# A change to a kernel

A Trainium2 kernel in Tile for eight cores. Each change is traced through the code before it is run; then its result is given, and at the end why.

## The inputs

From the reference program:

~~~python
kernel_name = 'mk_adj_preln_d2_adj_r2_860890'
~~~

The reference program's inputs, by name, type and shape, before any split over the cores:

~~~text
x: bfloat16 [2048, 256]
adj: bfloat16 [2048, 2048]
L0_gnn_W: bfloat16 [256, 256]
L0_gnn_attn_l: bfloat16 [256, 1]
L0_gnn_attn_r: bfloat16 [256, 1]
L1_gnn_W1: bfloat16 [256, 64]
L1_gnn_W2: bfloat16 [64, 64]
L1_gnn_W3: bfloat16 [256, 64]
L1_gnn_U1: bfloat16 [2, 256, 256]
L1_gnn_U2: bfloat16 [2, 256, 256]
L1_gnn_U3: bfloat16 [2, 256, 256]
L1_gnn_gamma: bfloat16 [256]
L1_gnn_beta: bfloat16 [256]
~~~

## The kernel

This version passes the check below.

~~~python
import math
import numpy as np
import concourse.bass as bass
from concourse import mybir
from concourse.masks import make_identity
AF = mybir.ActivationFunctionType
OP = mybir.AluOpType
AX = mybir.AxisListType
ET = mybir.EngineType
bf = mybir.dt.bfloat16
f32 = mybir.dt.float32
N_BIS = 8
RANGE = math.log(20480.0)
W = 258
def input_shard_spec():
    eight = ("core_a", "core_b", "hbm")
    return {"x": (eight, None), "adj": (eight, None)}
def kernel(tc, ins, outs):
    nc = tc.nc
    V, S, G, T = nc.vector, nc.scalar, nc.gpsimd, nc.tensor
    S.preload_act_table_set("natural_log_exp_and_others")
    with (
        tc.sbuf_pool(name="p", bufs=1) as p,
        tc.sbuf_pool(name="w2", bufs=2) as w2,
        tc.psum_pool(name="pb", bufs=1) as pb,
        tc.psum_pool(name="pa", bufs=2) as pa,
    ):
        def mk(shape, dt, name):
            return p.tile(shape, dt, name=name)
        turn = [0]
        def big(shape, dt=f32):
            u = turn[0]
            turn[0] = (u + 1) % 3
            return pb.tile(shape, dt, name="big%d" % u, offset=4096 * u)
        def single(u):
            return [pb.tile([128, 512], f32, name="f%d%d" % (u, k), offset=4096 * u + 2048 * k) for k in range(2)]
        def sm(shape, dt=f32):
            return pa.tile(shape, dt, name="sm")
        as_, aall = mk([128, 4], f32, "as_"), mk([128, 8, 4], f32, "aall")
        hs, hall = mk([128, 2, W], bf, "hs"), mk([128, 8, 2, W], bf, "hall")
        xs, xall = mk([128, 2, W], bf, "xs"), mk([128, 8, 2, W], bf, "xall")
        xas, xaall = mk([128, 2, W], bf, "xas"), mk([128, 8, 2, W], bf, "xaall")
        ks = [mk([64, 256], bf, "ks%d" % s) for s in range(2)]
        kall = [mk([128, 8, 256], bf, "kall%d" % s) for s in range(2)]
        fbs, fball = mk([128, 2, 512], bf, "fbs"), mk([128, 8, 2, 512], bf, "fball")
        css, csall = mk([128, 16], f32, "css"), mk([128, 16], f32, "csall")
        os_, oall = mk([128, 2, 256], bf, "os_"), mk([128, 8, 2, 256], bf, "oall")
        shared = [t[:] for t in (aall, hall, xall, xaall, csall)] + [fball[:, :, 0], fball[:, :, 1], oall[:, :, 0], oall[:, :, 1]] + [k[0:64] for k in kall]
        with (
            tc.manual_schedule(engines={ET.PE, ET.DVE, ET.Activation, ET.Pool}),
            tc.collective(replica_groups=[list(range(8))], shared_outs=shared, sems=11) as cc,
        ):
            sems = list(cc.sems)
            def gather(dst, src):
                waits.append(send(dst, src))
                wait()
            waits = []
            def wait():
                cc.wait_inc(*waits[0][:2], acquire=[waits[0][2]])
                waits.pop(0)
            def send(dst, src):
                sem = sems.pop(0)
                d = dst.rearrange("p r a b -> p r (a b)") if len(dst.shape) == 4 else dst
                s = src.rearrange("p a b -> p (a b)") if len(src.shape) == 3 else src
                n = cc.remote_dma_broadcast_einops(d, s, remote_sem=sem, repeat="R p f -> S p R f")
                return sem, n, dst
            x = mk([128, 2, 256], bf, "x")
            adj = mk([128, 2, 2048], bf, "adj")
            Ws = mk([128, 2, 256], bf, "Ws")
            alr = mk([128, 2, 2], bf, "alr")
            W1, W3 = mk([128, 2, 64], bf, "W1"), mk([128, 2, 64], bf, "W3")
            Wm2 = mk([64, 64], bf, "Wm2")
            gam, bet = mk([128, 256], bf, "gam"), mk([128, 256], bf, "bet")
            U = [mk([128, 2, 2, 256], bf, "U%d" % k) for k in range(3)]
            ld = nc.sync.dma_start
            ld(out=x[:], in_=ins["x"].rearrange("(t p) d -> p t d", p=128))
            ld(out=Ws[:], in_=ins["L0_gnn_W"].rearrange("(b p) o -> p b o", p=128))
            for k, nm in enumerate(("L0_gnn_attn_l", "L0_gnn_attn_r")):
                ld(out=alr[:, :, k:k + 1], in_=ins[nm].rearrange("(b p) o -> p b o", p=128))
            for t in range(2):
                ld(out=adj[:, t, :], in_=ins["adj"][t * 128:(t + 1) * 128, :])
            ld(out=W1[:], in_=ins["L1_gnn_W1"].rearrange("(b p) o -> p b o", p=128))
            ld(out=Wm2[:], in_=ins["L1_gnn_W2"][:, :])
            ld(out=W3[:], in_=ins["L1_gnn_W3"].rearrange("(b p) o -> p b o", p=128))
            TT = range(2)
            dum = mk([128, 512], bf, "dum")
            V.memset(dum[:], 0.0)
            idf = mk([128, 128], f32, "idf")
            idb = mk([128, 128], bf, "idb")
            idh = mk([128, N_BIS, 128], bf, "idh")
            make_identity(nc, idf[:])
            V.tensor_copy(idb[:], idf[:])
            one = mk([128, 1], bf, "one")
            neg = mk([128, 1], bf, "neg")
            sg = mk([128, 4], bf, "sg")
            kq_ = [mk([128, 4], f32, "kq%d" % k) for k in TT]
            eps = mk([128, 1], f32, "eps")
            mid = mk([128, 1], f32, "mid")
            G.memset(eps[:], 1e-5)
            G.memset(mid[:], -0.5 * RANGE)
            G.memset(one[:], 1.0)
            G.memset(neg[:], -1.0)
            for b in (sg, *kq_, as_):
                G.memset(b[:], 0.0)
            for b in (hs, xs, xas):
                G.memset(b[:, :, 256:258], 1.0)
            qT = [mk([128, 256], bf, "qT%d" % s) for s in range(2)]
            xm1 = mk([128, 2, 256], f32, "xm1")
            G.tensor_scalar(xm1[:], x[:], 1.0, None, OP.subtract)
            G.memset(kall[0][64:128], 0.0)
            G.memset(kall[0][64:65], 1.0)
            for q in qT:
                G.memset(q[64:128], 0.0)
            def warm(k, small=False):
                if k:
                    ps = sm([128, 512]) if small else big([128, 512])
                    for _ in range(k):
                        T.matmul(ps[:], lhsT=dum[:, 0:128], rhs=dum[:], start=True, stop=True)
            fill = []
            post = []
            def slot(k):
                for _ in range(k):
                    if post:
                        post.pop(0)()
                    if fill:
                        fill.pop(0)()
            def flush():
                while fill or post:
                    slot(1)
            WARM = (7, 19, 4, 0, 0, 0, 5, 3)
            warm(WARM[6])
            mv0 = mk([128, 2, 2], f32, "mv0")
            st0 = mk([128, 2, 6], f32, "st0")
            tmp0 = mk([128, 2, 256], f32, "tmp0")
            h0 = mk([128, 2, 256], bf, "h0")
            rs0 = mk([128, 2], f32, "rs0")
            WT = mk([128, 2, 256], bf, "WT")
            Wa = mk([128, 2, 2], bf, "Wa")
            h0T = mk([128, 2, 256], bf, "h0T")
            V.bn_stats(st0[:, 0, :], x[:, 0, :])
            V.bn_stats(st0[:, 1, :], x[:, 1, :])
            V.bn_aggr(mv0[:, 0, :], st0[:, 0, :])
            V.bn_aggr(mv0[:, 1, :], st0[:, 1, :])
            S.activation(rs0[:], mv0[:, :, 1], AF.Ln, bias=eps[:])
            S.activation(rs0[:], rs0[:], AF.Exp, scale=-0.5)
            psw = sm([128, 2, 2, 128], bf)
            for t in range(2):
                for b in range(2):
                    T.transpose(psw[:, b, t, :], Ws[:, t, b * 128:(b + 1) * 128], idb[:])
            warm(WARM[7])
            S.activation(WT[:], psw[:].rearrange("p b t i -> p b (t i)"), AF.Copy)
            for t in range(2):
                V.tensor_scalar(tmp0[:, t, :], x[:, t, :], mv0[:, t, 0:1], 0.0, OP.subtract, OP.max)
            pw = sm([128, 2, 2])
            for b in range(2):
                for o in range(2):
                    T.matmul(pw[:, b, :], lhsT=WT[:, o, b * 128:(b + 1) * 128], rhs=alr[:, o, :], start=o == 0, stop=o == 1)
            S.activation(Wa[:], pw[:], AF.Copy)
            ph0 = sm([128, 2, 2, 128], bf)
            for t in range(2):
                V.tensor_scalar(h0[:, t, :], tmp0[:, t, :], rs0[:, t:t + 1], None, OP.mult)
                for b in range(2):
                    T.transpose(ph0[:, b, t, :], h0[:, t, b * 128:(b + 1) * 128], idb[:])
            V.tensor_copy(h0T[:], ph0[:].rearrange("p b t i -> p b (t i)"))
            pab = big([128, 2, 512])
            pa2 = sm([128, 2])
            ph = big([128, 2, 512])
            for b in range(2):
                T.matmul(pab[:, 1, 0:256], lhsT=Wa[:, b, 1:2].to_broadcast([128, 128]), rhs=h0T[:, b, :], start=b == 0, stop=b == 1)
            for t in range(2):
                for b in range(2):
                    T.matmul(pa2[:, t:t + 1], lhsT=h0T[:, b, t * 128:(t + 1) * 128], rhs=Wa[:, b, 1:2], start=b == 0, stop=b == 1)
            V.tensor_reduce(as_[:, 2:3], pab[:, 1, 0:256], AX.X, OP.max)
            V.tensor_copy(as_[:, 0:2], pa2[:])
            waits.append(send(aall[:], as_[:]))
            for t in range(2):
                for b in range(2):
                    T.matmul(ph[:, t, 0:256], lhsT=h0T[:, b, t * 128:(t + 1) * 128], rhs=Ws[:, b, :], start=b == 0, stop=b == 1)
            V.tensor_copy(hs[:, 0, 0:256], ph[:, 0, 0:256])
            S.activation(hs[:, 1, 0:256], ph[:, 1, 0:256], AF.Copy)
            waits.append(send(hall[:], hs[:]))
            for k in range(3):
                G.dma_start(out=U[k][:], in_=ins["L1_gnn_U%d" % (k + 1)].rearrange("s (b p) o -> p s b o", p=128))
            G.dma_start(out=gam[:], in_=ins["L1_gnn_gamma"][:].partition_broadcast(128))
            G.dma_start(out=bet[:], in_=ins["L1_gnn_beta"][:].partition_broadcast(128))
            wait()
            for b in range(2):
                T.matmul(pab[:, 0, 0:256], lhsT=Wa[:, b, 0:1].to_broadcast([128, 128]), rhs=h0T[:, b, :], start=b == 0, stop=b == 1)
            a1b = mk([128, 256], f32, "a1b")
            S.activation(a1b[:], pab[:, 0, 0:256], AF.Copy)
            adjT = mk([128, 16, 256], bf, "adjT")
            psT = [None, None]
            def adjtr(g, t):
                if t == 0:
                    psT[g] = big([128, 8, 256], bf)
                for k in range(8):
                    j = 8 * g + k
                    T.transpose(psT[g][:, k, t * 128:(t + 1) * 128], adj[:, t, j * 128:(j + 1) * 128], idb[:])
            adjtr(0, 0)
            adjtr(0, 1)
            def adjev(q, eng):
                src = psT[q // 2][:, 4 * (q % 2):4 * (q % 2) + 4, :]
                if eng is V:
                    V.tensor_copy(adjT[:, 4 * q:4 * q + 4, :], src)
                else:
                    S.activation(adjT[:, 4 * q:4 * q + 4, :], src, AF.Copy)
            W1T = mk([64, 2, 128], bf, "W1T")
            W12 = mk([128, 2, 64], bf, "W12")
            psq = sm([64, 2, 128], bf)
            for b in range(2):
                T.transpose(psq[:, b, :], W1[:, b, :], idb[:])
            adjev(0, S)
            S.activation(W1T[:], psq[:], AF.Copy)
            a2x = mk([128, 1], f32, "a2x")
            bj = mk([128, 8, 2], f32, "bj")
            sp = mk([128, 256], f32, "sp")
            rj, F2 = mk([128, 16], f32, "rj"), mk([128, 16], f32, "F2")
            E2 = mk([128, 256], bf, "E2")
            V.tensor_reduce(a2x[:], aall[:, :, 2], AX.X, OP.max)
            V.tensor_scalar(sp[:], a1b[:], a2x[:], 0.0, OP.add, OP.max)
            V.tensor_scalar(bj[:], aall[:, :, 0:2], a2x[:], None, OP.subtract)
            S.activation(E2[:], sp[:], AF.Exp, scale=-0.8)
            bjf = bj[:].rearrange("p a b -> p (a b)")
            S.activation(rj[:], bjf, AF.Exp, scale=0.8)
            S.activation(F2[:], bjf, AF.Exp, scale=0.2)
            t13 = mk([128, 4, 256], bf, "t13")
            for j in (14, 15):
                G.tensor_scalar(t13[:, j - 12, :], E2[:], rj[:, j:j + 1], F2[:, j:j + 1], OP.max, OP.mult)
            wait()
            adjev(1, S)
            adjtr(1, 0)
            adjtr(1, 1)
            warm(WARM[0])
            pwq = sm([128, 2, 64])
            for b in range(2):
                T.matmul(pwq[:, b, :], lhsT=W1T[:, b, :], rhs=Wm2[:], start=True, stop=True)
            pcs = sm([128, 16])
            for j in range(16):
                for t in range(2):
                    T.matmul(pcs[:, j:j + 1], lhsT=adj[:, t, j * 128:(j + 1) * 128], rhs=one[:], start=t == 0, stop=t == 1)
            adjev(2, S)
            adjev(3, S)
            S.activation(W12[:], pwq[:], AF.Copy)
            S.activation(css[:], pcs[:], AF.Copy)
            mu = [mk([128, 16, 2, 66], bf, "mu%d" % t) for t in TT]
            sem = sems.pop(0)
            n = cc.remote_dma_broadcast_einops(csall[:], css[:], remote_sem=sem, rearrange="R p (S f) -> S p (R f)")
            cc.wait_inc(sem, n, acquire=[csall[:]])
            for n in range(N_BIS):
                G.tensor_scalar(idh[:, n, :], idf[:], 2.0 ** -(n + 2), None, OP.mult)
            for b in mu:
                G.memset(b[:, :, :, 64:66], 1.0)
            G.memset(kall[1][64:128], 0.0)
            G.memset(kall[1][64:65], 1.0)
            po = [sm([128, 257]) for t in range(2)]
            t4 = mk([128, 16, 256], bf, "t4")
            t1 = [None] * 4
            def l0a(g):
                if g == 3:
                    t1[g] = t13
                else:
                    t1[g] = w2.tile([128, 4, 256], bf, name="t1")
                for k in range(4 if g < 3 else 2):
                    j = 4 * g + k
                    V.tensor_scalar(t1[g][:, k, :], E2[:], rj[:, j:j + 1], F2[:, j:j + 1], OP.max, OP.mult)
            def l0b(g, a, b):
                V.tensor_tensor(t4[:, 4 * g + a:4 * g + b, :], t1[g][:, a:b, :], adjT[:, 4 * g + a:4 * g + b, :], OP.mult)
            l0a(0)
            for g in range(4):
                if g < 3:
                    l0a(g + 1)
                js = range(4 * g, 4 * g + 4)
                if g < 3:
                    l0b(g, 0, 4)
                    order = [(j, t) for j in js for t in TT]
                else:
                    l0b(g, 0, 2)
                    l0b(g, 2, 4)
                    order = [(j, t) for t in TT for j in js]
                for j, t in order:
                    T.matmul(po[t][:], lhsT=t4[:, j, t * 128:(t + 1) * 128], rhs=hall[:, j // 2, j % 2, 0:257], start=j == 0, stop=j == 15)
            prs = sm([128, 2])
            for t in TT:
                for j in range(16):
                    T.matmul(prs[:, t:t + 1], lhsT=adjT[:, j, t * 128:(t + 1) * 128], rhs=one[:], start=j == 0, stop=j == 15)
            warm(WARM[1])
            x1 = mk([128, 2, 256], f32, "x1")
            rd = mk([128, 2], f32, "rd")
            mv1 = mk([128, 2, 2], f32, "mv1")
            st1 = mk([128, 2, 6], f32, "st1")
            rs1 = mk([128, 2], f32, "rs1")
            xT = mk([128, 2, 256], bf, "xT")
            ez = mk([128, 2, 256], f32, "ez")
            rl = mk([128, 2, 256], f32, "rl")
            for t in TT:
                V.tensor_scalar(rd[:, t:t + 1], po[t][:, 256:257], 1e-9, None, OP.add)
            V.reciprocal(rd[:], rd[:])
            for t in TT:
                S.activation(ez[:, t, :], po[t][:, 0:256], AF.Exp, scale=rd[:, t:t + 1])
            V.scalar_tensor_tensor(rl[:, 1, :], po[1][:, 0:256], rd[:, 1:2], xm1[:, 1, :], OP.mult, OP.add)
            S.activation(rl[:, 0, :], po[0][:, 0:256], AF.Relu, scale=rd[:, 0:1])
            V.scalar_tensor_tensor(ez[:, 0, :], ez[:, 0, :], 1.0, xm1[:, 0, :], OP.min, OP.add)
            V.tensor_tensor(rl[:, 1, :], rl[:, 1, :], xm1[:, 1, :], OP.max)
            V.tensor_tensor(x1[:, 0, :], ez[:, 0, :], rl[:, 0, :], OP.add)
            V.bn_stats(st1[:, 0, :], x1[:, 0, :])
            V.scalar_tensor_tensor(x1[:, 1, :], ez[:, 1, :], 1.0, rl[:, 1, :], OP.min, OP.add)
            V.bn_aggr(mv1[:, 0, :], st1[:, 0, :])
            V.bn_stats(st1[:, 1, :], x1[:, 1, :])
            V.bn_aggr(mv1[:, 1, :], st1[:, 1, :])
            for t in TT:
                S.activation(rs1[:, t:t + 1], mv1[:, t, 1:2], AF.Ln, bias=eps[:])
                S.activation(rs1[:, t:t + 1], rs1[:, t:t + 1], AF.Exp, scale=-0.5)
            for t in TT:
                V.tensor_scalar(ez[:, t, :], x1[:, t, :], mv1[:, t, 0:1], 0.0, OP.subtract, OP.max)
                V.tensor_scalar(xs[:, t, 0:256], ez[:, t, :], rs1[:, t:t + 1], None, OP.mult)
            def xtr(src, dst, t):
                ps = big([128, 2, 128], bf)
                for b in range(2):
                    T.transpose(ps[:, b, :], src[:, t, b * 128:(b + 1) * 128], idb[:])
                if t:
                    V.tensor_copy(dst[:, :, t * 128:(t + 1) * 128], ps[:])
                else:
                    S.activation(dst[:, :, t * 128:(t + 1) * 128], ps[:], AF.Copy)
            def kproj(s, xt, t, pk):
                for b in range(2):
                    T.matmul(pk[:, t, 0:128], lhsT=W3[:, b, :], rhs=xt[:, b, t * 128:(t + 1) * 128], start=b == 0, stop=b == 1)
            def kev(s, t, pk):
                if t:
                    V.tensor_copy(ks[s][:, 128:256], pk[:, 1, 0:128])
                else:
                    S.activation(ks[s][:, 0:128], pk[:, 0, 0:128], AF.Copy)
            def qproj(s, xt):
                pq = big([64, 256])
                for b in range(2):
                    T.matmul(pq[:], lhsT=W12[:, b, :], rhs=xt[:, b, :], start=b == 0, stop=b == 1)
                S.activation(qT[s][0:64], pq[:], AF.Copy)
            pk = big([64, 2, 512])
            xtr(xs, xT, 0)
            warm(2, True)
            xtr(xs, xT, 1)
            kproj(0, xT, 0, pk)
            kev(0, 0, pk)
            warm(2, True)
            kproj(0, xT, 1, pk)
            kev(0, 1, pk)
            qproj(0, xT)
            warm(WARM[2])
            waits.append(send(kall[0][0:64], ks[0][:]))
            waits.append(send(xall[:], xs[:]))
            wait()
            wait()
            rc = mk([128, 2, 2], f32, "rc")
            cs = mk([128, 2], f32, "cs")
            V.tensor_reduce(cs[:], csall[:].rearrange("p (r f) -> p f r", r=8), AX.X, OP.add)
            for t in TT:
                V.tensor_scalar(rc[:, t, 0:1], prs[:, t:t + 1], 1.0, 1e-12, OP.add, OP.max)
                V.tensor_scalar(rc[:, t, 1:2], cs[:, t:t + 1], 1.0, 1e-12, OP.add, OP.max)
            V.reciprocal(rc[:], rc[:])
            x1b = mk([128, 2, 256], f32, "x1b")
            G.tensor_tensor(x1b[:], x1[:], bet[:, None, :].to_broadcast([128, 2, 256]), OP.add)
            eT = mk([128, 2, 16, 128], bf, "eT")
            lg = mk([128, 2, 1024], bf, "lg")
            fm = [mk([128, 16, 128], bf, "mf%d" % t) for t in TT]
            me = [mk([128, 16, 128], bf, "me%d" % t) for t in TT]
            def attend(s, xx, early, finish):
                nm = "a%d" % s
                q = qT[s]
                kf = kall[s][:].rearrange("p r i -> p (r i)")
                nmx = mk([128, 2], bf, nm + "nmx")
                mx = mk([128, 2, 2], f32, nm + "mx")
                nc9 = mk([128, 2], f32, nm + "nc9")
                F = mk([128, 4], f32, nm + "F")
                turn[0] = 0
                def row(t, c):
                    ps = big([128, 1024])
                    for h in range(2):
                        T.matmul(ps[:, h * 512:(h + 1) * 512], lhsT=q[:, t * 128:(t + 1) * 128], rhs=kf[:, c * 1024 + h * 512:c * 1024 + (h + 1) * 512], start=True, stop=True)
                    return ps
                def fold(o):
                    for a, b in ((lg[:, 0, 0:512], lg[:, 0, 512:1024]), (lg[:, 1, 0:512], lg[:, 1, 512:1024]), (lg[:, 0, 0:512], lg[:, 1, 0:512])):
                        V.tensor_tensor(a, a, b, OP.max)
                    V.tensor_reduce(o, lg[:, 0, 0:512], AX.X, OP.max, negate=True)
                def ev(c, ps):
                    S.activation(lg[:, c, :], ps[:], AF.Copy)
                def negmax():
                    V.tensor_scalar(nmx[:, 0:1], mx[:, 0, 0:1], mx[:, 0, 1:2], -1.0, OP.max, OP.mult)
                def bcmax(t):
                    ps = sm([128, 128])
                    T.matmul(ps[:], lhsT=nmx[:, t:t + 1].to_broadcast([128, 128]), rhs=idb[:], start=True, stop=True)
                    return ps
                def expT(t, c):
                    ps = big([128, 8, 128])
                    for k in range(8):
                        j = 8 * c + k
                        T.matmul(ps[:, k, :], lhsT=kf[:, j * 128:(j + 1) * 128], rhs=q[:, t * 128:(t + 1) * 128], start=True, stop=True)
                    S.activation(eT[:, t, 8 * c:8 * c + 8, :], ps[:], AF.Exp)
                ps00, ps01, ps10 = row(0, 0), row(0, 1), row(1, 0)
                V.tensor_reduce(mx[:, 0, 0:1], ps00[:], AX.X, OP.max)
                ev(0, ps10)
                ps11 = row(1, 1)
                V.tensor_reduce(mx[:, 0, 1:2], ps01[:], AX.X, OP.max)
                ev(1, ps11)
                negmax()
                warm(WARM[3 + s], True)
                slot(FILL0[0])
                pn = bcmax(0)
                S.activation(q[64:65, 0:128], pn[64:65, :], AF.Copy)
                expT(0, 0)
                expT(0, 1)
                fold(nmx[:, 1:2])
                slot(FILL0[1])
                pn = bcmax(1)
                slot(FILL0[2])
                def uni(t, c):
                    V.tensor_scalar(mu[t][:, 8 * c:8 * c + 8, :, 0:64], eT[:, t, 8 * c:8 * c + 8, :].rearrange("p j (h i) -> p j h i", h=2), math.exp(-0.5 * RANGE), None, OP.is_ge)
                def sl(h):
                    return slice(64 * h, 64 * h + 64)
                def fmm(t, h, m, w):
                    for j in range(16):
                        T.matmul(dg[2 * t + h][:, 0:w], lhsT=eT[:, t, j, :], rhs=m[:, j, 0:w], start=j == 0, stop=j == 15)
                def uf(t):
                    for h in TT:
                        fmm(t, h, mu[t][:, :, h, :], 65)
                V.tensor_copy(q[64:65, 128:256], pn[64:65, :])
                uni(0, 0)
                uni(0, 1)
                expT(1, 0)
                expT(1, 1)
                (f0, f1), (k0, k1), (f2, f3) = single(2), single(0), single(1)
                dg = [f0, f1, f2, f3]
                kb = [k0, k1]
                slot(FILL0[3])
                uf(0)
                slot(FILL0[4])
                tbs = [None] * 4
                tbf = [None] * 2
                pend = []
                def upd(i, n):
                    t, h = i // 2, i % 2
                    if n == 1 and h == 0:
                        V.tensor_scalar(nc9[:, t:t + 1], dg[i][:, 64:65], -0.9, None, OP.mult)
                    junk = w2.tile([128, 64], f32, name="junk")
                    V.tensor_tensor_reduce(junk[sl(h)], dg[i][sl(h), 0:64], idf[sl(h), sl(h)], 1.0, 0.0, OP.mult, OP.add, F[sl(h), i:i + 1])
                    ident = idh[:, n - 1, sl(h)]
                    o = kb[h][:, t * 64:t * 64 + 64]
                    if n > 1:
                        lk = kq_[(n - 1) % 2][:, i:i + 1].bitcast(bf)[:, 1:2]
                        T.matmul(o, lhsT=lk.to_broadcast([128, 128]), rhs=idb[:, sl(h)], start=True, stop=False)
                    if n == N_BIS:
                        T.matmul(o, lhsT=neg[:].to_broadcast([128, 128]), rhs=ident, start=False, stop=False)
                    S.activation(sg[sl(h), i:i + 1], F[sl(h), i:i + 1], AF.Sign, bias=nc9[sl(h), t:t + 1])
                    drain()
                    T.matmul(o, lhsT=sg[:, i:i + 1].to_broadcast([128, 128]), rhs=ident, start=n == 1, stop=True)
                    if n < N_BIS:
                        tbs[i] = w2.tile([128, 64], bf, name="tb%d" % i)
                        d = tbs[i][:]
                    else:
                        if h == 0:
                            tbf[t] = w2.tile([128, 128], bf, name="tbf%d" % t)
                        d = tbf[t][:, sl(h)]
                    def tail():
                        S.activation(d, o, AF.Exp, scale=RANGE, bias=mid[:])
                        if n < N_BIS:
                            k = kq_[n % 2]
                            S.activation(k[sl(h), i:i + 1], sg[sl(h), i:i + 1], AF.Identity, scale=2.0 ** -(n + 1), bias=kq_[1 - n % 2][sl(h), i:i + 1] if n > 1 else 0.0)
                    pend.append(tail)
                def drain():
                    while pend:
                        pend.pop(0)()
                def mask(i, n):
                    t, h = i // 2, i % 2
                    m = w2.tile([128, 16, 64], bf, name="m%d" % i)
                    V.tensor_tensor(m[:], eT[:, t, :, sl(h)], tbs[i][:, None, :].to_broadcast([128, 16, 64]), OP.is_ge)
                    fmm(t, h, m, 64)
                upd(0, 1)
                uni(1, 0)
                upd(1, 1)
                drain()
                uni(1, 1)
                uf(1)
                for n in range(2, N_BIS + 1):
                    if s == 0 and n == 5:
                        flush()
                        wait()
                        wait()
                        step2_fills()
                    mask(0, n)
                    if n == 2:
                        upd(2, 1)
                    upd(3, n - 1)
                    slot(FILL(n, 0))
                    mask(1, n)
                    upd(0, n)
                    slot(FILL(n, 1))
                    mask(2, n)
                    upd(1, n)
                    slot(FILL(n, 2))
                    mask(3, n)
                    upd(2, n)
                    slot(FILL(n, 3))
                ap = [None, None]
                def fmask(t, a, b):
                    V.tensor_tensor(fm[t][:, a:b, :], eT[:, t, a:b, :], tbf[t][:, None, :].to_broadcast([128, b - a, 128]), OP.is_ge)
                def fmul(t, a, b, eng=V):
                    eng.tensor_tensor(me[t][:, a:b, :], fm[t][:, a:b, :], eT[:, t, a:b, :], OP.mult)
                def fagg(t, a, b, last=False):
                    if a == 0:
                        ap[t] = big([128, 257])
                    for j in range(a, b):
                        T.matmul(ap[t][:], lhsT=me[t][:, j, :], rhs=xx[:, j // 2, j % 2, 0:257], start=j == 0, stop=last and j == b - 1)
                fmask(0, 0, 8)
                upd(3, N_BIS)
                drain()
                slot(2) if s == 0 else flush()
                fmul(0, 0, 8)
                fagg(0, 0, 8)
                fmask(0, 8, 16)
                fmul(0, 13, 16, G)
                slot(1)
                fmul(0, 8, 13)
                fagg(0, 8, 13)
                fagg(0, 13, 16, True)
                fmask(1, 8, 16)
                fmul(1, 12, 16, G)
                fmask(1, 0, 8)
                slot(1)
                early(ap, 0)
                fmul(1, 0, 8)
                fagg(1, 0, 8)
                early(ap, 1)
                early(ap, 2)
                fmul(1, 8, 12)
                fagg(1, 12, 16)
                fagg(1, 8, 12, True)
                early(ap, 3)
                finish(ap)
            ZA = mk([128, 2, 256], f32, "ZA")
            ee = mk([128, 2, 512], f32, "ee")
            xfT = mk([128, 2, 256], bf, "xfT")
            st = {}
            def smooth0(b, j):
                if j == 0:
                    st["ps"] = sm([128, 256])
                ps = st["ps"]
                if j < 16:
                    T.matmul(ps[:], lhsT=xall[:, j // 2, j % 2, b * 128:(b + 1) * 128], rhs=adjT[:, j, :], start=j == 0, stop=False)
                else:
                    T.matmul(ps[:], lhsT=idb[:], rhs=xT[:, b, :], start=False, stop=True)
                    post.append(lambda: S.activation(xfT[:, b, :], ps[:], AF.Copy))
            def uprod(t):
                ps = sm([128, 512])
                for k in TT:
                    for b in TT:
                        T.matmul(ps[:, k * 256:(k + 1) * 256], lhsT=xfT[:, b, t * 128:(t + 1) * 128], rhs=U[k][:, 1, b, :], start=b == 0, stop=b == 1)
                def ev(k):
                    S.activation(fbs[:, t, k * 256:(k + 1) * 256], ps[:, k * 256:(k + 1) * 256], AF.Copy, scale=rc[:, t, k:k + 1])
                    if k:
                        waits.append(send(fball[:, :, t], fbs[:, t]))
                for k in TT:
                    post.append(lambda k=k: ev(k))
            def smooth1(t, j):
                if j == 0:
                    st["ps"] = sm([128, 512])
                ps = st["ps"]
                if j < 16:
                    u, r = j // 8, j % 8
                    T.matmul(ps[:], lhsT=adjT[:, 2 * r + u, t * 128:(t + 1) * 128], rhs=fball[:, r, u, :], start=j == 0, stop=False)
                elif j < 18:
                    for b in TT:
                        k = j - 16
                        T.matmul(ps[:, k * 256:(k + 1) * 256], lhsT=xfT[:, b, t * 128:(t + 1) * 128], rhs=U[k][:, 0, b, :], start=False, stop=False)
                else:
                    T.matmul(ps[:], lhsT=idb[:], rhs=fbs[:, t, :], start=False, stop=True)
                    def ev(k):
                        c = slice(k * 256, (k + 1) * 256)
                        S.activation(ee[:, t, c], ps[:, c], AF.Copy, scale=rc[:, t, k:k + 1])
                        if k:
                            G.tensor_tensor(ee[:, t, 0:256], ee[:, t, 0:256], ee[:, t, c], OP.add)
                    for k in TT:
                        post.append(lambda k=k: ev(k))
            def zadd(t):
                G.tensor_tensor(ZA[:, t, :], ZA[:, t, :], ee[:, t, 0:256], OP.add)
            def skip():
                pass
            def z0(t):
                ps = sm([128, 256])
                T.matmul(ps[:], lhsT=idb[:], rhs=xs[:, t, 0:256], start=True, stop=False)
                for b in TT:
                    T.matmul(ps[:], lhsT=xaT[:, b, t * 128:(t + 1) * 128], rhs=U[2][:, 0, b, :], start=False, stop=b == 1)
                post.append(lambda: S.activation(ZA[:, t, :], ps[:], AF.Copy))
            def vstep(t):
                ps = big([128, 256])
                for b in range(2):
                    T.matmul(ps[:], lhsT=xaT[:, b, t * 128:(t + 1) * 128], rhs=U[2][:, 1, b, :], start=b == 0, stop=b == 1)
                S.activation(xas[:, t, 0:256], ps[:], AF.Copy)
            rr = mk([128, 2], f32, "rr")
            xaT = mk([128, 2, 256], bf, "xaT")
            dgr = mk([128, 2, 128], bf, "dgr")
            def xnorm(ap, t, then=None):
                V.reciprocal(rr[:, t:t + 1], ap[t][:, 256:257])
                S.activation(xas[:, t, 0:256], ap[t][:, 0:256], AF.Copy)
                if then:
                    then()
                V.tensor_scalar(dgr[:, t, :], idb[:], rr[:, t:t + 1], None, OP.mult)
                ps = big([128, 2, 128])
                for b in range(2):
                    T.matmul(ps[:, b, :], lhsT=xas[:, t, b * 128:(b + 1) * 128], rhs=dgr[:, t, :], start=True, stop=True)
                if t:
                    V.tensor_copy(xaT[:, :, 128:256], ps[:])
                else:
                    S.activation(xaT[:, :, 0:128], ps[:], AF.Copy)
            def early0(ap, k):
                if k == 1:
                    xnorm(ap, 0)
            GAP = (2, 2, 0, 0)
            def finish0(ap):
                pk = big([64, 2, 512])
                kproj(1, xaT, 0, pk)
                slot(GAP[0])
                xnorm(ap, 1, lambda: kev(1, 0, pk))
                slot(GAP[1])
                kproj(1, xaT, 1, pk)
                kev(1, 1, pk)
                qproj(1, xaT)
            FILL, FILL0 = lambda n, k: 2 if n < 4 else 1, (8, 3, 4, 4, 4)
            fill.extend(lambda b=b, j=j: smooth0(b, j) for b in TT for j in range(17))
            fill.append(skip)
            fill.extend(lambda t=t: uprod(t) for t in TT)
            fill.append(skip)
            def step2_fills():
                fill.extend(lambda t=t, j=j: smooth1(t, j) for t in TT for j in range(19))
                fill.extend([skip, skip])
                fill.extend(lambda t=t: zadd(t) for t in TT)
            attend(0, xall, early0, finish0)
            waits.append(send(kall[1][0:64], ks[1][:]))
            for t in TT:
                vstep(t)
            waits.append(send(xaall[:], xas[:]))
            fill[:0] = [lambda t=t: z0(t) for t in TT]
            wait()
            wait()
            slot(GAP[3])
            FILL, FILL0 = lambda n, k: 1, (4, 2, 1, 2, 2)
            mv = mk([128, 2, 2], f32, "mv2")
            stt = mk([128, 2, 6], f32, "st2")
            rs = mk([128, 2], f32, "rs2")
            def zstat(ap, t, k):
                if k == 0:
                    V.reciprocal(rr[:, t:t + 1], ap[t][:, 256:257])
                if k == 1:
                    V.scalar_tensor_tensor(ZA[:, t, :], ap[t][:, 0:256], rr[:, t:t + 1], ZA[:, t, :], OP.mult, OP.add)
                if k == 2:
                    V.bn_stats(stt[:, t, :], ZA[:, t, :])
                if k == 3:
                    V.bn_aggr(mv[:, t, :], stt[:, t, :])
                    S.activation(rs[:, t:t + 1], mv[:, t, 1:2], AF.Ln, bias=eps[:])
                    S.activation(rs[:, t:t + 1], rs[:, t:t + 1], AF.Exp, scale=-0.5)
            def fin(t):
                V.scalar_tensor_tensor(ez[:, t, :], ZA[:, t, :], mv[:, t, 0:1], gam[:], OP.subtract, OP.mult)
                V.scalar_tensor_tensor(os_[:, t, :], ez[:, t, :], rs[:, t:t + 1], x1b[:, t, :], OP.mult, OP.add)
            def early1(ap, k):
                zstat(ap, 0, k)
                if k == 3:
                    fin(0)
                    waits.append(send(oall[:, :, 0], os_[:, 0]))
            def finish1(ap):
                for k in range(4):
                    zstat(ap, 1, k)
                fin(1)
            attend(1, xaall, early1, finish1)
            waits.append(send(oall[:, :, 1], os_[:, 1]))
            wait()
            wait()
        ov = outs[0].rearrange("(r t p) d -> p r t d", p=128, t=2)
        for t, eng in enumerate((nc.sync, nc.scalar)):
            eng.dma_start(out=ov[:, :, t], in_=oall[:, :, t])
~~~

## The check

Each version is built for the chip and then run in the instruction-level simulator with its race detector on. The run must end, and the outputs must be finite and agree with the reference within bounds. A version can fail by a data race, a semaphore race, a deadlock, NaN or inf, wrong values, a read of memory that it has not written, or a refusal by the build. The simulator fills memory that was never written with NaN and refuses most reads of bytes that still belong to an earlier tile. Tile gives a tile its slot at its first write; tiles of one tag take their slots in the order in which the code first writes them, while other ready work may be reordered; a deadlock over slots is found when the kernel is built.

## Change 1, to the kernel above

~~~diff
--- before.py
+++ after.py
@@ -511,19 +511,18 @@
                 fmask(0, 0, 8)
                 upd(3, N_BIS)
                 drain()
-                slot(2) if s == 0 else flush()
+                if s:
+                    flush()
                 fmul(0, 0, 8)
                 fagg(0, 0, 8)
                 fmask(0, 8, 16)
                 fmul(0, 13, 16, G)
-                slot(1)
                 fmul(0, 8, 13)
                 fagg(0, 8, 13)
                 fagg(0, 13, 16, True)
                 fmask(1, 8, 16)
                 fmul(1, 12, 16, G)
                 fmask(1, 0, 8)
-                slot(1)
                 early(ap, 0)
                 fmul(1, 0, 8)
                 fagg(1, 0, 8)
@@ -547,17 +546,17 @@
                 else:
                     T.matmul(ps[:], lhsT=idb[:], rhs=xT[:, b, :], start=False, stop=True)
                     post.append(lambda: S.activation(xfT[:, b, :], ps[:], AF.Copy))
-            def uprod(t):
-                ps = sm([128, 512])
-                for k in TT:
-                    for b in TT:
-                        T.matmul(ps[:, k * 256:(k + 1) * 256], lhsT=xfT[:, b, t * 128:(t + 1) * 128], rhs=U[k][:, 1, b, :], start=b == 0, stop=b == 1)
-                def ev(k):
+            def uprod(t, k):
+                if k == 0:
+                    st["ps"] = sm([128, 512])
+                ps = st["ps"]
+                for b in TT:
+                    T.matmul(ps[:, k * 256:(k + 1) * 256], lhsT=xfT[:, b, t * 128:(t + 1) * 128], rhs=U[k][:, 1, b, :], start=b == 0, stop=b == 1)
+                def ev():
                     S.activation(fbs[:, t, k * 256:(k + 1) * 256], ps[:, k * 256:(k + 1) * 256], AF.Copy, scale=rc[:, t, k:k + 1])
                     if k:
                         waits.append(send(fball[:, :, t], fbs[:, t]))
-                for k in TT:
-                    post.append(lambda k=k: ev(k))
+                post.append(ev)
             def smooth1(t, j):
                 if j == 0:
                     st["ps"] = sm([128, 512])
@@ -612,7 +611,7 @@
             def early0(ap, k):
                 if k == 1:
                     xnorm(ap, 0)
-            GAP = (2, 2, 0, 0)
+            GAP = (1, 2, 0, 0)
             def finish0(ap):
                 pk = big([64, 2, 512])
                 kproj(1, xaT, 0, pk)
@@ -622,11 +621,10 @@
                 kproj(1, xaT, 1, pk)
                 kev(1, 1, pk)
                 qproj(1, xaT)
-            FILL, FILL0 = lambda n, k: 2 if n < 4 else 1, (8, 3, 4, 4, 4)
+            FILL, FILL0 = lambda n, k: 2 if n < 3 or n == 3 and k < 3 else 1, (7, 3, 4, 4, 4)
             fill.extend(lambda b=b, j=j: smooth0(b, j) for b in TT for j in range(17))
             fill.append(skip)
-            fill.extend(lambda t=t: uprod(t) for t in TT)
-            fill.append(skip)
+            fill.extend(lambda t=t, k=k: uprod(t, k) for t in TT for k in TT)
             def step2_fills():
                 fill.extend(lambda t=t, j=j: smooth1(t, j) for t in TT for j in range(19))
                 fill.extend([skip, skip])
@@ -636,11 +634,11 @@
             for t in TT:
                 vstep(t)
             waits.append(send(xaall[:], xas[:]))
-            fill[:0] = [lambda t=t: z0(t) for t in TT]
+            fill[-4:-2] = [lambda t=t: z0(t) for t in TT] + [skip]
             wait()
             wait()
             slot(GAP[3])
-            FILL, FILL0 = lambda n, k: 1, (4, 2, 1, 2, 2)
+            FILL, FILL0 = lambda n, k: 1, (3, 2, 2, 2, 2)
             mv = mk([128, 2, 2], f32, "mv2")
             stt = mk([128, 2, 6], f32, "st2")
             rs = mk([128, 2], f32, "rs2")
@@ -669,8 +667,3 @@
                 fin(1)
             attend(1, xaall, early1, finish1)
             waits.append(send(oall[:, :, 1], os_[:, 1]))
-            wait()
-            wait()
-        ov = outs[0].rearrange("(r t p) d -> p r t d", p=128, t=2)
-        for t, eng in enumerate((nc.sync, nc.scalar)):
-            eng.dma_start(out=ov[:, :, t], in_=oall[:, :, t])
~~~

### Trace

1. Hunks in order.
 - `attend` tail: `slot(2) if s == 0 else flush()` becomes `if s: flush()`, and two `slot(1)` calls go. This touches the `fill`/`post` queues.
 - `uprod(t)` becomes `uprod(t, k)`. The `sm` tile is kept in `st["ps"]`, with one `post` entry per call.
 - `GAP[0]` goes from 2 to 1.
 - The first `FILL, FILL0` changes. `fill` gets four `uprod` entries and loses one `skip`.
 - `fill[:0]` becomes `fill[-4:-2]`, for the `z0` entries plus a `skip`.
 - The second `FILL0` is `(3, 2, 2, 2, 2)`.
 - End of kernel: two `wait()` calls, `ov`, and both output `dma_start` calls are removed.

2. First-stage queue in `attend(0)`. The entries are 2 × 17 `smooth0`, one `skip` and four `uprod`, 39 in all. `FILL0` sums to 7+3+4+4+4 = 22. For n=2, four trips of 2 reach 30. For n=3, 2+2+2+1 reach 37. For n=4, the first two slots issue entries 38 and 39, the third runs the last `post` entry, and the fourth finds both lists empty. At n=5 `flush()` therefore has nothing left, and both `send(fball...)` calls have been made. The two `wait()` calls pop two real entries, since `kall[0]` and `xall` were popped earlier. There is no empty-list pop and no wait without a sender.

3. Does `xfT` hold both halves before `uprod(0, 0)`? Entry 34 is `smooth0(1, 16)`, which posts the copy into `xfT[:, 1, :]`. Entry 35 is `skip`, and `slot` pops `post` before `fill`, so the copy is issued there. Entry 36 is `uprod(0, 0)`. The write precedes the read in the code, so the dependency is traced in that direction.

4. `uprod(t, k)` over the PSUM tile. `uprod(0, 0)` allocates and writes columns 0:256. The next slot first issues `ev` for k=0, then `uprod(0, 1)` fetches the same tile from `st["ps"]`. No other `fill` entry sets `st["ps"]` between the two. The k=1 matmul has `start=b == 0`, which clears the bank's written bits. The Trainium skill's PSUM page says that only bits are cleared, not data, and the k=0 group has finished accumulating, so its values survive. ScalarE reading one half while TensorE writes the other is the same-bank collision that page warns of. Both accesses are to one tile, and Tile serializes two engines on one bank within a tensor. `ps`, `t` and `k` are locals of each call, so late binding does not mix them.

5. `sm` slots in `attend(0)`, two of them. The b=0 accumulator is first written in the first `slot(7)` and needs 17 entries. `bcmax(0)` takes the other slot after entry 7, and `S.activation(q[64:65, 0:128], pn...)` is its last reader. `bcmax(1)` after entry 10 takes that released slot. `V.tensor_copy(q[64:65, 128:256], pn...)` reads it after entry 14. The b=1 tile begins at entry 18, after that read is issued and after the b=0 copy issued by the same slot. No third live `sm` tile arises.

6. Second stage. `step2_fills` adds 38 `smooth1`, two `skip` and two `zadd`, 42 entries. With n=5..8 there are 16 slots. `GAP` adds 1+2, giving 19. These are exactly the t=0 `smooth1` entries, with two `ev` calls left in `post`. The remaining 23 entries are 19 `smooth1`, `skip`, `skip`, `zadd(0)`, `zadd(1)`. The slice `fill[-4:-2]` covers the two skips, so the tail becomes `z0(0)`, `z0(1)`, `skip`, `zadd(0)`, `zadd(1)`.

7. Does `zadd` read `ZA` before `z0` fills it? Entry 19 leaves `post` = [ev0, ev1]. Slot 20 issues ev0 and `z0(0)`. Slot 21 issues ev1 and `z0(1)`, leaving [ZA0, ZA1]. Slot 22 issues the ZA0 copy and `skip`. Slot 23 issues the ZA1 copy, then `zadd(0)`. Slot 24 issues `zadd(1)`. Both copies come before their additions, and `ee` for t=1 is complete at slot 21.

8. `sm` slots in `attend(1)`. `slot(3)` issues ev0 with the new t=1 tile, then ev1, which ends the t=0 tile, then j=2. `bcmax(0)` gets the released slot, and `bcmax(1)` after entry 5 gets it again. `z0(0)` at slot 20 takes the spare slot. `z0(1)` at slot 21 comes after ev1 of the t=1 tile. No slot cycle appears. n=2..4 bring the 11 `FILL0` slots to 23 and n=5 issues the 24th, so `flush()` has at most leftovers, well before `zstat` reads `ZA`.

9. Removed slots in the `attend` tail for s=0: no `wait()` sat inside those `slot` calls, and at that point the queue held only `smooth1` work, accounted for in step 6. `xaT` is written in `early0` and `finish0` before the `z0` entries are inserted.

10. End of kernel. The sends use 11 semaphores: `aall`, `hall`, `csall`, `kall0`, `xall`, two `fball`, `kall1`, `xaall` and two `oall`, equal to `sems=11`. The removed waits were the ones for `oall[:, :, 0]` and `oall[:, :, 1]`. What now reads `oall`? Nothing. What now writes `outs[0]`? The only lines that named it were `ov = outs[0].rearrange(...)` and the two `eng.dma_start(out=ov[:, :, t], in_=oall[:, :, t])`. All are deleted and nothing replaces them.

11. Consequence: `outs[0]` is not written by any instruction. Memory never written holds NaN in the simulator, so the whole output compared with the reference is NaN. Separately, two remote broadcasts complete with no wait on their semaphores. Whether the collective's close or the build objects to that is not visible in the printed lines.

12. Weighing. The rescheduling of fills closes on every count: 39, 42 and 24 entries, with slots and writers before readers. The missing output store is certain on every schedule. The unwaited `oall` sends could bring a semaphore or build complaint earlier, but no printed line shows such a check. The forecast is a run that reaches its end with an output full of NaN.

Verdict before the run: it produces NaN or inf (chance of passing: 2 in 100).

### Result

The version failed with a semaphore race.

~~~text
concourse.bass_interp.WorkerRaceCondition: Worker process crashed during simulation: 5 (exit code 1), 6 (exit code 1), 7 (exit code 1), 8 (exit code 1)
Worker 5 raised bass_rust.SemaphoreRace: Pool (I-4641) clears semaphore 110:collective_9_88 from 2 to 0 but is not ordered after these increments of it, which may then land after it:
core 4 (I-2638) (incremented it to 2)
(The other workers' errors are in this exception's `raised`, and on stderr.)
~~~

## Trying a fix

Step 10 found the deleted waits and store. `collective_9_88` is likely the tenth popped semaphore, `oall[:, :, 0]`; Pool I-4641 clears it from 2, unordered after core 4's I-2638. Restoring both `wait()` calls announces the counts; restoring the two `dma_start` calls orders the reads and writes `outs[0]`.

~~~diff
--- before.py
+++ after.py
@@ -668,2 +668,7 @@
             attend(1, xaall, early1, finish1)
             waits.append(send(oall[:, :, 1], os_[:, 1]))
+            wait()
+            wait()
+        ov = outs[0].rearrange("(r t p) d -> p r t d", p=128, t=2)
+        for t, eng in enumerate((nc.sync, nc.scalar)):
+            eng.dma_start(out=ov[:, :, t], in_=oall[:, :, t])
~~~

Exactly two entries remain in `waits`, one per half of `oall`, so both counts are announced before the collective's semaphores are cleared, and each output DMA waits for its half. The remaining risk is the rescheduled fills, which the first failure could have hidden. Their counts of 39, 42 and 24 close, the two `sm` slots suffice, and both `ZA` copies precede `zadd`, so a pass is much the likelier result. Chance of passing: 93 in 100.

The patched version passed the check.

The run confirms that the tail and the kept fill changes pass together. It does not test the waits without the stores; the patched version was not run on a chip. The patch cures the fault and gives up only the deletion of the tail. "restoring the two `dma_start` calls orders the reads" is false: the `acquire` buffer of each `wait()` orders them, and the stores only read `oall` and write `outs[0]`.

## Why change 1 failed

At the kernel's end an arrival count is waited for only if it is announced, and a send announces nothing by itself. In this kernel `wait()` is the only caller of `cc.wait_inc` for an `oall` half, and it protected both before the change. `collective_9_88` is slot 9, the tenth popped, which `send(oall[:, :, 0], os_[:, 0])` takes; with its count unannounced, nothing orders Pool's clearing of it after core 4's increment. A separate rule decides the output: the deleted stores were its only writes.

On a chip nothing printed shows this late increment spoiling the run.

The trace in hindsight. Step 10 reached the place, and step 11 then left it: "Whether the collective's close or the build objects to that is not visible in the printed lines." Step 12 then ranked the unwritten output first because "no printed line shows such a check". The check's own text lists a semaphore race. Eleven semaphores were taken and only nine counts announced: eight by `wait()` and one by the direct `cc.wait_inc` for `csall`. That left slots 9 and 10 unannounced on every schedule, and the race was reported before any output could be compared.

Step 11 assumed that the run ends and that outputs are then compared. It did not get that far; NaN in `outs[0]` was never observed. Step 10 was right that no instruction writes `outs[0]`, and the patched version restores those writes.

The counts of 39, 42 and 24 fill entries in steps 2, 6 and 8 recount correctly, and the patched version keeps those lines. Step 9 says that the queue "held only `smooth1` work"; it also held the two `skip` and two `zadd` entries that step 6 counts, and nothing turned on that.

To carry over. When a change removes the end of a collective kernel, match each `send` to a `cc.wait_inc` on its semaphore. The arrival of a push whose count is never announced is not waited for at the end. Where nothing else orders the clearing of its semaphore after its increments, that clearing is reported, here before any output was compared.
